# A change to a kernel

A Trainium2 kernel in raw Bass. Each change is traced through the code before it is run; then its result is given, and at the end why.

## The inputs

The reference program's inputs, by name, type and shape:

~~~text
x: float32 [10000, 512]
src: int32 [2500]
dst: int32 [2500]
L0_gnn_W: float32 [512, 512]
L0_gnn_b: float32 [512]
L0_mix_W_in: float32 [512, 512]
L0_mix_b_in: float32 [512]
L0_mix_Wq: float32 [64, 32]
L0_mix_Wk: float32 [64, 32]
L0_mix_Wv: float32 [64, 64]
L0_mix_W_out: float32 [512, 512]
L0_mix_b_out: float32 [512]
L0_ffn_Wg: float32 [512, 8]
L0_ffn_W1: float32 [8, 512, 32]
L0_ffn_b1: float32 [8, 32]
L0_ffn_W2: float32 [8, 32, 512]
L0_ffn_b2: float32 [8, 512]
L0_ffn_ln_g: float32 [512]
L0_ffn_ln_b: float32 [512]
L0_ffn_out_g: float32 [512]
L0_ffn_out_b: float32 [512]
~~~

## The kernel

This version passes the check below. Parts that the changes do not touch are left out, as marked.

~~~python
from contextlib import ExitStack
import concourse.bass as bass
from concourse import mybir
ALU = mybir.AluOpType
ACT = mybir.ActivationFunctionType
AX = mybir.AxisListType
F32 = mybir.dt.float32
F16 = mybir.dt.float16
I32 = mybir.dt.int32
U32 = mybir.dt.uint32
ROP = bass.bass_isa.ReduceOp
P = 128
N, D = 10000, 512
# ... lines 14 to 16 left out
EXPERTS, HID = 8, 32
HC = EXPERTS * HID
ZC = HC + EXPERTS
# ... lines 20 to 25 left out
EPS = 1e-5
ACT_SCALE = 1024.0
W_TOP = 2.0 ** 14
EXP_MASK = 0x7F800000
SPARE = P
class Tile:
    def __init__(self, base, unroll=1, j=None):
        self.base, self.unroll, self.j = base, unroll, j
        self.n = base if j is None else j * unroll + base
    def slot(self, ring):
        return self.base % ring
    def uses(self, ring):
        if self.j is None:
            return self.base // ring
        return self.j * (self.unroll // ring) + self.base // ring
    def rows(self):
        return TAIL if self.j is None and self.base == TILES - 1 else P
def over_tiles(eng, unroll, stages):
    ahead, behind = max(o for o, _ in stages), min(o for o, _ in stages)
    start = unroll * -(-(unroll - behind) // unroll)
    count = (TILES - 1 - ahead - start) // unroll
    def peeled(lo, hi):
        for s in range(lo, hi):
            for o, body in stages:
                if 0 <= s + o < TILES:
                    body(Tile(s + o))
    peeled(-ahead, start)
    with eng.Fori(0, count) as j:
        for c in range(unroll):
            for o, body in stages:
                body(Tile(start + c + o, unroll, j))
    peeled(start + count * unroll, TILES - behind)
def stand_alone(eng):
    eng.nop(nofuse=True)
class Mem:
    def __init__(self, nc, stack, lasting):
        self.nc, self.stack, self.lasting, self.own = nc, stack, lasting, []
    def sb(self, name, shape, dt=F32):
        return self.stack.enter_context(self.nc.sbuf_tensor(name, shape, dt))
# ... lines 65 to 74 left out
    def sems(self, name, n):
        return [self.sem(f"{name}{i}") for i in range(n)]
# ... lines 77 to 80 left out
    def sb(self, name, shape, dt=F32):
        count = 1
        for n in shape[1:]:
            count *= n
        words = -(-count * (2 if dt == F16 else 4) // 4)
        view = self.flat[0:shape[0], self.at:self.at + words]
        self.at += words
        if dt != F32:
            view = view.bitcast(dt)
        if len(shape) == 3:
            view = view.rearrange("p (a b) -> p a b", a=shape[1])
        if len(shape) == 4:
            view = view.rearrange("p (a b c) -> p a b c", a=shape[1], b=shape[2])
        return view
class Chain:
    def __init__(self, eng, sem):
        self.eng, self.sem, self.n = eng, sem, 0
# ... lines 98 to 102 left out
def split(own, nc, jobs):
    for hi, lo, value, scale in jobs:
        own.do(nc.vector.tensor_scalar(hi, value, scale, None, ALU.mult))
    own.settle()
    for hi, lo, value, scale in jobs:
        own.do(nc.vector.scalar_tensor_tensor(lo, value, scale, hi, ALU.mult, ALU.subtract))
def power_of_two(nc, out, value):
    return nc.vector.tensor_scalar(out.bitcast(I32), value.bitcast(I32), EXP_MASK, None, ALU.bitwise_and)
def prepare(nc, keep, src, dst, W_gnn, W_in, b_in, Wq, Wk, dinv_table, y_table):
    with ExitStack() as st:
# ... lines 113 to 159 left out
        with nc.Block() as block:
# ... lines 161 to 185 left out
            def _(sp):
# ... lines 187 to 193 left out
                sp.dma_start(y_table[N:N + SPARE, :], zero[:]).then_inc(spare_out, 16)
# ... lines 195 to 258 left out
            def _(dve):
                own = Chain(dve, dve_own)
                own.do(nc.vector.memset(keep.bias16[:], 0.0))
                own.do(nc.vector.memset(keep.ones_b[:], ACT_SCALE))
# ... lines 263 to 282 left out
                nc.vector.tensor_scalar(deg[:], ps_d[:, 0:TILES], 1.0, None, ALU.add).then_inc(deg_ok, 1)
                dve.wait_ge(dstrow_in, 16)
                dve.wait_ge(earlier_ok, 1)
                for j in range(ETILES):
                    own.do(nc.vector.scalar_tensor_tensor(junk[:], dstrow[:, j * P:(j + 1) * P],
                                                          keep.dstf[:, j:j + 1], earlier[:], ALU.is_equal,
                                                          ALU.mult, accum_out=prev[:, j:j + 1]))
                    own.settle()
                own.do(nc.vector.tensor_scalar(prev[:], prev[:], 0.0, None, ALU.is_gt))
                own.do(nc.vector.tensor_scalar(move[:], keep.dstf[:], -1.0, spare[:], ALU.mult, ALU.add))
# ... lines 293 to 295 left out
                own.do(nc.vector.tensor_tensor(move[:], move[:], keep.dstf[:], ALU.add))
# ... lines 297 to 321 left out
                own.do(nc.vector.tensor_scalar(keep.unscale[:], pow2[:], 1.0 / (W_TOP * ACT_SCALE), None, ALU.mult))
# ... lines 323 to 335 left out
def first_pass(nc, keep, x, h_table, y_table):
    with ExitStack() as st:
        m = Mem(nc, st, keep.lasting)
        X, R = 4, 2
# ... lines 340 to 354 left out
        x_in = m.sems("a_x_in", X)
        y_out = m.sems("a_y_out", X)
        h_out = m.sems("a_h_out", R)
        (stats_ok, mv_ok, var_ok, rstd_ok, mean_ok, xn_ok, xT_ps, xT_hi_ok, xT_lo_ok, qk_ps, h_ps, k_ok, kmax_ok,
         top_ok, less_ok, exp_ok, total_ok, recip_ok, q_ok, q_ps, qT_hi_ok, qT_lo_ok, h_ok, y_ok) = (
            m.sem("a_" + n) for n in (
                "stats_ok", "mv_ok", "var_ok", "rstd_ok", "mean_ok", "xn_ok", "xT_ps", "xT_hi_ok", "xT_lo_ok",
                "qk_ps", "h_ps", "k_ok", "kmax_ok", "top_ok", "less_ok", "exp_ok", "total_ok", "recip_ok", "q_ok",
                "q_ps", "qT_hi_ok", "qT_lo_ok", "h_ok", "y_ok"))
        def heads(ap):
            return ap.rearrange("p (h s) -> p h s", h=HEADS)
        with nc.Block() as block:
            @block.sync
            def _(sp):
                def load(t):
                    if t.base >= X:
                        sp.wait_ge(y_out[t.slot(X)], 16 * t.uses(X))
                    r = t.rows()
                    sp.dma_start(xb[0:r, t.slot(X), :], x[bass.ds(t.n * P, r), :]).then_inc(x_in[t.slot(X)], 16)
                def store(t):
                    r = t.rows()
                    sp.wait_ge(h_ok, t.n + 1)
                    sp.dma_start(h_table[bass.ds(t.n * P, r), :], hb[0:r, t.slot(R), :]
                                 ).then_inc(h_out[t.slot(R)], 16)
                    sp.wait_ge(y_ok, t.n + 1)
                    sp.dma_start(y_table[bass.ds(t.n * P, r), :], xb[0:r, t.slot(X), :]
                                 ).then_inc(y_out[t.slot(X)], 16)
                over_tiles(sp, X, [(3, load), (0, store)])
# ... lines 383 to 387 left out
            def _(pool):
                def rstd(t):
                    b = t.slot(R)
                    pool.wait_ge(mv_ok, t.n + 1)
                    stand_alone(pool)
                    nc.gpsimd.tensor_scalar(var[:, b], mv[:, b, 1:2], EPS, ACT_SCALE ** -2, ALU.add, ALU.mult
                                            ).then_inc(var_ok, 1)
                    nc.gpsimd.tensor_copy(keep.mean[:, bass.ds(t.n, 1)], mv[:, b, 0:1]).then_inc(mean_ok, 1)
                    pool.wait_ge(var_ok, t.n + 1)
                    nc.gpsimd.tensor_tensor(keep.rstd[:, bass.ds(t.n, 1)], var[:, b], keep.mhalf[:], ALU.pow
                                            ).then_inc(rstd_ok, 1)
                over_tiles(pool, X, [(2, rstd)])
            @block.vector
            def _(dve):
                def norm(t):
# ... lines 403 to 406 left out
                    nc.vector.tensor_scalar(xn[:, t.slot(R), :], xb[:, t.slot(X), :],
                                            keep.mean[:, bass.ds(t.n, 1)], keep.rstd[:, bass.ds(t.n, 1)],
                                            ALU.subtract, ALU.mult).then_inc(xn_ok, 1)
                def statistics(t):
                    dve.wait_ge(x_in[t.slot(X)], 16 * (t.uses(X) + 1))
                    nc.vector.bn_stats(stats[:, t.slot(R), :], xb[:, t.slot(X), :]).then_inc(stats_ok, 1)
                def aggregate(t):
# ... lines 414 to 416 left out
                    stand_alone(dve)
# ... lines 418 to 444 left out
                def totals(t):
                    dve.wait_ge(exp_ok, t.n + 1)
                    nc.vector.tensor_reduce(total[:, t.slot(R), :], heads(qb[:, t.slot(R), :]), AX.X, ALU.add
# ... lines 448 to 457 left out
                def low_q(t):
                    dve.wait_ge(qT_hi_ok, t.n + 1)
                    nc.vector.scalar_tensor_tensor(keep.qT_lo[:, t.n, :], ps_q[:, t.slot(R), 0:QC], ACT_SCALE,
                                                   keep.qT_hi[:, t.n, :], ALU.mult, ALU.subtract
                                                   ).then_inc(qT_lo_ok, 1)
                def self_loop(t):
                    dve.wait_ge(h_ok, t.n + 1)
                    nc.vector.scalar_tensor_tensor(xb[:, t.slot(X), :], hb[:, t.slot(R), :],
                                                   keep.dinv[:, bass.ds(t.n, 1)], xb[:, t.slot(X), :],
                                                   ALU.mult, ALU.add).then_inc(y_ok, 1)
                over_tiles(dve, X, [(1, norm), (-1, row_max), (-1, less_max), (2, statistics), (-1, column_max),
# ... lines 469 to 471 left out
            def _(act):
# ... lines 473 to 478 left out
                def keep_k(t):
                    act.wait_ge(less_ok, t.n + 1)
                    nc.scalar.activation(keep.k[:, t.n, :], ps_qk[:, t.slot(R), QC:2 * QC], ACT.Identity,
                                         scale=keep.unscale[:, 0:1]).then_inc(k_ok, 1)
                def exponent(t):
                    b = t.slot(R)
                    act.wait_ge(less_ok, t.n + 1)
                    nc.scalar.activation(qb[:, b, :], qb[:, b, :], ACT.Exp, scale=keep.unscale[:, 0:1]
                                         ).then_inc(exp_ok, 1)
                def high_q(t):
                    act.wait_ge(q_ps, t.n + 1)
                    nc.scalar.activation(keep.qT_hi[:, t.n, :], ps_q[:, t.slot(R), 0:QC], ACT.Copy,
                                         scale=ACT_SCALE).then_inc(qT_hi_ok, 1)
                def h_rows(t):
                    b = t.slot(R)
                    act.wait_ge(h_ps, t.n + 1)
                    if t.base >= R:
                        act.wait_ge(h_out[b], 16 * t.uses(R))
                        act.wait_ge(y_ok, t.n + 1 - R)
                    nc.scalar.activation(hb[:, b, :], ps_h[:, b, :], ACT.Identity,
                                         scale=keep.hcoef[:, bass.ds(t.n, 1)]).then_inc(h_ok, 1)
                over_tiles(act, X, [(-1, keep_k), (-1, exponent), (0, h_rows), (1, high_half), (-2, high_q)])
            @block.tensor
            def _(pe):
                def parts(b):
                    return ((xT_hi, keep.w_hi), (xT_lo, keep.w_hi), (xT_hi, keep.w_lo))
                def h_product(t):
                    b = t.slot(R)
                    pe.wait_ge(xT_lo_ok, t.n + 1)
                    if t.base >= R:
                        pe.wait_ge(h_ok, t.n + 1 - R)
# ... lines 510 to 543 left out
                over_tiles(pe, X, [(0, h_product), (1, transposes), (0, qk_product), (-1, q_transposes)])
def second_pass(nc, keep, x, dst, h_table, y_table, dinv_table):
    with ExitStack() as st:
        m = Mem(nc, st, keep.lasting)
        X, R = 4, 2
# ... lines 549 to 566 left out
        x_in = m.sems("b_x_in", X)
# ... lines 568 to 575 left out
        def etile(t):
            return t.uses(X)
        with nc.Block() as block:
            @block.sync
            def _(sp):
# ... lines 581 to 583 left out
                def load(t):
# ... lines 585 to 587 left out
                    sp.dma_start(xb[0:r, t.slot(X), :], x[bass.ds(t.n * P, r), :]).then_inc(x_in[t.slot(X)], 16)
                over_tiles(sp, X, [(3, load)])
            @block.gpsimd
            def _(pool):
# ... lines 592 to 594 left out
                def gather(t):
# ... lines 596 to 601 left out
                    for n, table in enumerate((keep.src, keep.dst)):
                        nc.gpsimd.tensor_copy(index[:, n:n + 1], table[:, bass.ds(j, 1)]).then_inc(index_ok, 1)
                    pool.wait_ge(index_ok, j * 2 + 2)
                    stand_alone(pool)
                    pool.indirect_dma_start(hsrc[:], None, h_table, bass.IndirectOffsetOnAxis(
                        index[:, 0:1], 0)).then_inc(hsrc_in, 16)
                    stand_alone(pool)
                    pool.indirect_dma_start(dst_dinv[:], None, dinv_table, bass.IndirectOffsetOnAxis(
                        index[:, 1:2], 0)).then_inc(dinv_in, 16)
                def scatter(t):
# ... lines 612 to 617 left out
                    nc.gpsimd.tensor_copy(index[:, 2:3], keep.target[:, bass.ds(j, 1)]).then_inc(target_ok, 1)
                    pool.wait_ge(target_ok, j + 1)
                    stand_alone(pool)
                    pool.indirect_dma_start(y_table, bass.IndirectOffsetOnAxis(index[:, 2:3], 0), msg[:], None,
                                            compute_op=ALU.add).then_inc(added, 16)
                def add_up(t):
# ... lines 624 to 626 left out
                    nc.gpsimd.tensor_tensor(kacc[0:r, :], kacc[0:r, :], kb[0:r, t.slot(R), :], ALU.add
                                            ).then_inc(kacc_ok, 1)
                over_tiles(pool, X, [(2, gather), (0, add_up), (-2, scatter)])
                pool.wait_ge(added, 16 * ETILES)
            @block.vector
            def _(dve):
                nc.vector.memset(ln_act[:], 8.317766166719343).then_inc(ln_ok, 1)
                dve.wait_ge(kmax_ready, 1)
                def norm(t):
                    dve.wait_ge(x_in[t.slot(X)], 16 * (t.uses(X) + 1))
                    r = t.rows()
                    nc.vector.tensor_scalar(xb[0:r, t.slot(X), :], xb[0:r, t.slot(X), :],
                                            keep.mean[0:r, bass.ds(t.n, 1)], keep.rstd[0:r, bass.ds(t.n, 1)],
# ... lines 640 to 666 left out
                def same_target(t):
# ... lines 668 to 674 left out
                    nc.vector.tensor_scalar(same[:], dstrow[:, bass.ds(j * P, P)], keep.dstf[:, bass.ds(j, 1)],
                                            None, ALU.is_equal).then_inc(same_ok, 1)
                over_tiles(dve, X, [(1, less_max), (1, norm), (1, same_target), (0, high_k), (0, low_x),
                                    (0, low_k)])
                dve.wait_ge(ksum_ps, 1)
                nc.vector.tensor_scalar(keep.rk[:], ps_s[:, 0:2], ACT_SCALE, None, ALU.mult).then_inc(rk_ok, 1)
# ... lines 681 to 689 left out
            def _(act):
                act.wait_ge(ln_ok, 1)
                def exponent(t):
# ... lines 693 to 695 left out
                    nc.scalar.activation(kb[0:r, b, :], kb[0:r, b, :], ACT.Exp, bias=ln_act[0:r]).then_inc(exp_ok, 1)
# ... lines 697 to 703 left out
                def message(t):
# ... lines 705 to 711 left out
                    nc.scalar.activation(msg[:], ps_e[:], ACT.Identity, scale=dst_dinv[:]).then_inc(msg_ok, 1)
                over_tiles(act, X, [(1, exponent), (1, high_x), (-1, message)])
            @block.tensor
            def _(pe):
# ... lines 716 to 735 left out
                over_tiles(pe, X, [(0, products), (0, sum_edges)])
# ... lines 737 to 741 left out
def fold(nc, keep, f, W_in, b_in, Wv, W_out, b_out, gnn_b, Wg, W1, b1, W2, b2, ln_g, ln_b, out_g, out_b):
    with ExitStack() as st:
# ... lines 744 to 754 left out
        w1 = m.sb("f_w1", [P, KD, ZC])
        w1g = m.sb("f_w1g", [P, KD, ZC])
# ... lines 757 to 767 left out
        scale = m.sb("f_scale", [P, 4])
# ... lines 769 to 774 left out
        ps_z = m.ps("fp_z", [P, D])
# ... lines 776 to 780 left out
        sem = {n: m.sem("f_" + n) for n in names}
        with nc.Block() as block:
            @block.sync
            def _(sp):
# ... lines 785 to 792 left out
                sp.dma_start(w1[:, :, HC:ZC], Wg.rearrange("(k p) e -> p k e", p=P)).then_inc(sem["w1_in"], 16)
# ... lines 794 to 798 left out
            def _(act):
# ... lines 800 to 812 left out
                act.dma_start(f.zbias[:, 0:HC], b1.rearrange("e j -> (e j)").rearrange("(a n) -> a n", a=1)
                              .to_broadcast([P, HC])).then_inc(sem["b1_in"], 16)
                for v, tile in ((out_g, f.gain), (out_b, f.offset)):
# ... lines 816 to 831 left out
            def _(pool):
                nc.gpsimd.memset(wv[:], 0.0).then_inc(sem["wv_filled"], 1)
                nc.gpsimd.memset(f.zbias[:], 0.0).then_inc(sem["filled"], 1)
# ... lines 835 to 843 left out
            def _(pe):
# ... lines 845 to 864 left out
                for k in range(KD):
                    last = nc.tensor.matmul(ps_z[:, 0:ZC], lbB[:, k, :], w1[:, k, :], start=(k == 0),
# ... lines 867 to 885 left out
            def _(dve):
# ... lines 887 to 909 left out
                own.do(nc.vector.tensor_tensor(f.zbias[:], ps_z[:, 0:ZC], f.zbias[:], ALU.add))
                own.settle()
                nc.vector.tensor_reduce(peak[:, 4:5], f.zbias[:], AX.X, ALU.max, apply_absolute_value=True
# ... lines 913 to 915 left out
                for j in range(PAIRS):
                    for h in range(2):
# ... lines 918 to 920 left out
                        nc.vector.tensor_scalar(u[rows, j, at:at + SLICE], ps_u[rows, src_at:src_at + SLICE],
                                                bcol[rows, j:j + 1], None, ALU.add).then_inc(sem["u_ok"], 1)
                dve.wait_ge(sem["row_in"], 32)
                own.do(nc.vector.tensor_tensor(row[:, 0, :], row[:, 0, :], row[:, 1, :], ALU.add))
# ... lines 925 to 927 left out
                own.do(nc.vector.tensor_tensor(mm[0:SLICE, 0, :], mm[0:SLICE, 0, :], row[:, 0, :], ALU.add))
                own.settle()
                nc.vector.tensor_reduce(peak[:, 0:1], mm[:], AX.XY, ALU.max, apply_absolute_value=True
                                        ).then_inc(sem["peaks_ok"], 1)
                dve.wait_ge(sem["peaks_ok"], 5)
                nc.vector.tensor_scalar(peak[:], peak[:], 1e-25, None, ALU.max).then_inc(sem["peaks_ok"], 1)
                dve.wait_ge(sem["peak_all_ok"], 1)
                own.do(nc.vector.tensor_copy(bound[:, 0:2], peak_all[:, 0:2]))
                own.do(nc.vector.scalar_tensor_tensor(bound[:, 2:3], peak_all[:, 1:2], float(D), peak_all[:, 4:5],
                                                      ALU.mult, ALU.add))
                own.settle()
                own.do(power_of_two(nc, pow2[:, 0:3], bound[:, 0:3]))
                own.settle()
                own.do(nc.vector.reciprocal(scale[:, 0:3], pow2[:, 0:3]))
                own.settle()
                own.do(nc.vector.tensor_scalar(scale[:, 0:3], scale[:, 0:3], W_TOP, None, ALU.mult))
                own.settle()
                own.do(nc.vector.tensor_scalar(bound[:, 3:4], peak_all[:, 3:4], scale[:, 2:3], 1.0 / ACT_SCALE,
                                               ALU.mult, ALU.mult))
                own.settle()
                own.do(nc.vector.tensor_tensor(bound[:, 3:4], bound[:, 3:4], peak_all[:, 2:3], ALU.max))
                own.settle()
                own.do(power_of_two(nc, pow2[:, 3:4], bound[:, 3:4]))
                own.settle()
                own.do(nc.vector.reciprocal(scale[:, 3:4], pow2[:, 3:4]))
                own.settle()
                own.do(nc.vector.tensor_scalar(scale[:, 3:4], scale[:, 3:4], W_TOP, None, ALU.mult))
                own.settle()
                own.do(nc.vector.tensor_scalar(b2scale[:], scale[:, 3:4], scale[:, 2:3], 1.0 / ACT_SCALE,
                                               ALU.mult, ALU.mult))
                own.do(nc.vector.tensor_scalar(f.hscale[:], scale[:, 2:3], 1.0 / ACT_SCALE, None, ALU.mult))
                own.do(nc.vector.tensor_scalar(f.m_unscale[:], pow2[:, 0:1], 1.0 / (W_TOP * ACT_SCALE), None,
                                               ALU.mult))
                own.do(nc.vector.tensor_scalar(f.z_unscale[:], pow2[:, 1:2], 1.0 / (W_TOP * ACT_SCALE), None,
                                               ALU.mult))
                own.do(nc.vector.tensor_scalar(f.o_unscale[:], pow2[:, 2:3], pow2[:, 3:4],
                                               ACT_SCALE / (W_TOP * W_TOP), ALU.mult, ALU.mult))
                own.settle()
                split(own, nc, [(f.m_hi[:, c, :], f.m_lo[:, c, :], mm[:, c, :], scale[:, 0:1]) for c in range(2)]
                      + [(f.w1_hi[:, k, :], f.w1_lo[:, k, :], w1g[:, k, :], scale[:, 1:2]) for k in range(KD)]
                      + [(f.w2_hi[:, c, :], f.w2_lo[:, c, :], w2[:, c, :], scale[:, 3:4]) for c in range(2)])
                own.settle()
                nc.vector.tensor_scalar(b2_hi[:], b2t[:], b2scale[0:EXPERTS], None, ALU.mult
                                        ).then_inc(sem["b2_ok"], 1)
                dve.wait_ge(sem["b2_ok"], 1)
                nc.vector.scalar_tensor_tensor(b2_lo[:], b2t[:], b2scale[0:EXPERTS], b2_hi[:], ALU.mult,
                                               ALU.subtract).then_inc(sem["b2_ok"], 1)
                dve.wait_ge(sem["b2_ok"], 2)
        m.clear_sems()
# ... lines 977 to 989 stand in the diff
        hb = m.sb("c_h", [P, R, HC])
        hT_hi = m.sb("c_hT_hi", [P, R, HC], F16)
        hT_lo = m.sb("c_hT_lo", [P, R, HC], F16)
        conf3 = m.sb("c_conf3", [P, R, 3, EXPERTS], F16)
# ... lines 994 to 1001 stand in the diff
        var2 = m.sb("c_var2", [P, R, 1])
        rs1 = m.sb("c_rs1", [P, R, 2])
        rs2 = m.sb("c_rs2", [P, R, 1])
# ... lines 1005 to 1011 stand in the diff
        conf = m.sb("c_conf", [P, R, 3, EXPERTS])
        hconf = m.sb("c_hconf", [P, R, EXPERTS])
        ps_a = m.ps("cp_a", [P, R, D])
        ps_x = m.ps("cp_x", [P, D])
        ps_z = m.ps("cp_z", [P, D])
# ... lines 1017 to 1045 stand in the diff
            def _(pe):
                def attention(t):
                    b = t.slot(R)
                    if t.base >= R:
                        pe.wait_ge(sem["x1_ok"], t.n + 1 - R)
                    for c in range(2):
                        for n, (qs, ms) in enumerate(((keep.qT_hi, f.m_hi), (keep.qT_lo, f.m_hi),
                                                      (keep.qT_hi, f.m_lo))):
                            last = nc.tensor.matmul(ps_a[:, b, :], qs[:, t.n, c * P:(c + 1) * P], ms[:, c, :],
                                                    start=(c == 0 and n == 0), stop=(c == 1 and n == 2))
                    last.then_inc(sem["a_ps"], 1)
                def x2_transposes(t):
                    pe.wait_ge(sem["x2_ok"], t.n + 1)
                    if t.base >= 1:
                        pe.wait_ge(sem["xT_lo_ok"], t.n)
                    for k in range(KD):
                        last = nc.tensor.transpose(ps_x[:, k * P:(k + 1) * P],
                                                   x2[:, t.slot(X), k * P:(k + 1) * P], keep.ident[:])
                    last.then_inc(sem["xT_ps"], 1)
                def first_layer(t):
                    b = t.slot(R)
                    pe.wait_ge(sem["xT_lo_ok"], t.n + 1)
                    if t.base >= 1:
                        pe.wait_ge(sem["z_ok"], t.n)
                    for k in range(KD):
                        for n, (xs, ws) in enumerate(((xT_hi, f.w1_hi), (xT_lo, f.w1_hi), (xT_hi, f.w1_lo))):
                            last = nc.tensor.matmul(ps_z[:, 0:ZC], xs[:, b, k * P:(k + 1) * P], ws[:, k, :],
                                                    start=(k == 0 and n == 0), stop=(k == KD - 1 and n == 2))
                    last.then_inc(sem["z_ps"], 1)
                def h_transposes(t):
                    b = t.slot(R)
                    pe.wait_ge(sem["conf3_ok"], t.n + 1)
                    if t.base >= 1:
                        pe.wait_ge(sem["hT_lo_ok"], t.n)
                        pe.wait_ge(sem["confT_ok"], t.n)
                    nc.tensor.transpose(ps_c[:, 0:P], conf3[:, b].rearrange("p a e -> p (a e)"), f.ident16[:])
                    pe.wait_ge(sem["h_ok"], t.n + 1)
                    for c in range(2):
                        last = nc.tensor.transpose(ps_h[:, c * P:(c + 1) * P], hb[:, b, c * P:(c + 1) * P],
                                                   keep.ident[:])
                    last.then_inc(sem["hT_ps"], 1)
                def second_layer(t):
                    b = t.slot(R)
                    pe.wait_ge(sem["hT_lo_ok"], t.n + 1)
                    pe.wait_ge(sem["confT_ok"], t.n + 1)
                    if t.base >= R:
                        pe.wait_ge(sem["t_ok"], t.n + 1 - R)
                    nc.tensor.matmul(ps_o[:, b, :], confT[:, b, :], f.b2s[:], start=True, stop=False)
                    for c in range(2):
                        for n, (hs, ws) in enumerate(((hT_hi, f.w2_hi), (hT_lo, f.w2_hi), (hT_hi, f.w2_lo))):
# ... lines 1096 to 1112 stand in the diff
                    b = t.slot(R)
                    dve.wait_ge(sem["xT_hi_ok"], t.n + 1)
                    nc.vector.tensor_tensor(xT_lo[:, b, :], ps_x[:], xT_hi[:, b, :], ALU.subtract
                                            ).then_inc(sem["xT_lo_ok"], 1)
                def hidden(t):
                    b = t.slot(R)
                    dve.wait_ge(sem["z_ps"], t.n + 1)
# ... lines 1120 to 1126 stand in the diff
                    dve.wait_ge(sem["z_ok"], t.n + 1)
                    stand_alone(dve)
                    nc.vector.max(best[:, b, :], zb[:, b, HC:ZC]).then_inc(sem["best_ok"], 1)
                    dve.wait_ge(sem["best_ok"], t.n + 1)
                    stand_alone(dve)
                    nc.vector.max_index(best_at[:, b, :], best[:, b, :], zb[:, b, HC:ZC]
                                        ).then_inc(sem["best_at_ok"], 1)
                def confidence(t):
                    b = t.slot(R)
                    dve.wait_ge(sem["share_ok"], t.n * 3 + 3)
                    for n in range(2):
                        nc.vector.tensor_scalar(conf[:, b, n, :], f.iota[:], gate[:, b, n:n + 1],
                                                gate[:, b, 4 + n:5 + n], ALU.is_equal, ALU.mult
                                                ).then_inc(sem["picked_ok"], 1)
                    dve.wait_ge(sem["picked_ok"], t.n * 2 + 2)
                    nc.vector.tensor_tensor(conf[:, b, 2, :], conf[:, b, 0, :], conf[:, b, 1, :], ALU.add
                                            ).then_inc(sem["conf_ok"], 1)
                    dve.wait_ge(sem["conf_ok"], t.n + 1)
                    nc.vector.tensor_scalar(hconf[:, b, :], conf[:, b, 2, :], f.hscale[:], None, ALU.mult
                                            ).then_inc(sem["hconf_ok"], 1)
                    if t.base >= R:
                        dve.wait_ge(sem["hT_ps"], t.n + 1 - R)
                    nc.vector.tensor_copy(conf3[:, b, 0:3:2, :],
                                          conf[:, b, 2, :].unsqueeze(1).to_broadcast([P, 2, EXPERTS])
                                          ).then_inc(sem["conf_hi_ok"], 1)
                    dve.wait_ge(sem["conf_hi_ok"], t.n + 1)
                    nc.vector.tensor_tensor(conf3[:, b, 1, :], conf[:, b, 2, :], conf3[:, b, 0, :], ALU.subtract
                                            ).then_inc(sem["conf3_ok"], 1)
                def weigh(t):
                    b = t.slot(R)
                    dve.wait_ge(sem["gelu_ok"], t.n + 1)
                    dve.wait_ge(sem["hconf_ok"], t.n + 1)
                    nc.vector.tensor_tensor(hb[:, b, :].rearrange("p (e j) -> p e j", e=EXPERTS),
                                            hb[:, b, :].rearrange("p (e j) -> p e j", e=EXPERTS),
                                            hconf[:, b, :].unsqueeze(2).to_broadcast([P, EXPERTS, HID]),
                                            ALU.mult).then_inc(sem["h_ok"], 1)
                def low_h(t):
                    b = t.slot(R)
                    dve.wait_ge(sem["hT_hi_ok"], t.n + 1)
                    nc.vector.tensor_tensor(hT_lo[:, b, :], ps_h[:, 0:HC], hT_hi[:, b, :], ALU.subtract
                                            ).then_inc(sem["hT_lo_ok"], 1)
                def add_experts(t):
                    q, b = t.slot(X), t.slot(R)
                    dve.wait_ge(sem["o_ps"], t.n + 1)
                    nc.vector.scalar_tensor_tensor(x2[:, q, :], ps_o[:, b, :], f.o_unscale[:], x2[:, q, :],
                                                   ALU.mult, ALU.add, accum_out=sum2[:, b]
                                                   ).then_inc(sem["t_ok"], 1)
                def gain(t):
                    b = t.slot(R)
                    dve.wait_ge(sem["n_ok"], t.n + 1)
                    nc.vector.tensor_tensor(nb[:, b, :], nb[:, b, :], f.gain[:], ALU.mult
                                            ).then_inc(sem["gained_ok"], 1)
                def finish(t):
                    b, q = t.slot(R), t.slot(X)
                    dve.wait_ge(sem["gained_ok"], t.n + 1)
                    dve.wait_ge(sem["offset_ok"], t.n + 1)
                    if t.base >= R:
# ... lines 1184 to 1191 stand in the diff
                    b, q = t.slot(R), t.slot(X)
                    act.wait_ge(sem["shift1_ok"], t.n + 1)
                    if t.base >= X:
                        act.wait_ge(sem["n_ok"], t.n + 1 - X)
                    nc.scalar.activation(x2[:, q, :], x1[:, q, :], ACT.Identity, bias=shift1[:, b],
                                         scale=rs1[:, b, 0:1]).then_inc(sem["x2_ok"], 1)
                def norm2(t):
                    b, q = t.slot(R), t.slot(X)
                    act.wait_ge(sem["shift2_ok"], t.n + 1)
                    if t.base >= R:
                        act.wait_ge(sem["o_ok"], t.n + 1 - R)
                    nc.scalar.activation(nb[:, b, :], x2[:, q, :], ACT.Identity, bias=shift2[:, b],
# ... lines 1204 to 1216 stand in the diff
                    act.wait_ge(sem["xT_ps"], t.n + 1)
                    if t.base >= R:
                        act.wait_ge(sem["z_ps"], t.n + 1 - R)
                    nc.scalar.activation(xT_hi[:, b, :], ps_x[:], ACT.Copy).then_inc(sem["xT_hi_ok"], 1)
                def gelu(t):
                    b = t.slot(R)
                    act.wait_ge(sem["z_ok"], t.n + 1)
                    if t.base >= R:
                        act.wait_ge(sem["hT_ps"], t.n + 1 - R)
                    nc.scalar.activation(hb[:, b, :], zb[:, b, 0:HC], ACT.Gelu_apprx_tanh
                                         ).then_inc(sem["gelu_ok"], 1)
                def tanh(t):
                    b = t.slot(R)
                    act.wait_ge(sem["gap_ok"], t.n + 1)
                    nc.scalar.activation(gate[:, b, 3:4], gate[:, b, 2:3], ACT.Tanh, scale=0.5
                                         ).then_inc(sem["tanh_ok"], 1)
                def high_h(t):
                    b = t.slot(R)
                    act.wait_ge(sem["hT_ps"], t.n + 1)
                    if t.base >= R:
# ... lines 1237 to 1276 stand in the diff
                    g = gate[:, b, :]
                    pool.wait_ge(sem["best_ok"], t.n + 1)
                    nc.gpsimd.tensor_tensor(g[:, 2:3], best[:, b, 0:1], best[:, b, 1:2], ALU.subtract
                                            ).then_inc(sem["gap_ok"], 1)
                    pool.wait_ge(sem["best_at_ok"], t.n + 1)
                    stand_alone(pool)
                    nc.gpsimd.tensor_copy(g[:, 0:2], best_at[:, b, 0:2]).then_inc(sem["share_ok"], 1)
                    pool.wait_ge(sem["tanh_ok"], t.n + 1)
                    half = ACT_SCALE / 2
                    stand_alone(pool)
                    nc.gpsimd.tensor_scalar(g[:, 4:5], g[:, 3:4], half, half, ALU.mult, ALU.add
# ... lines 1288 to 1322 stand in the diff
            out_g, out_b, out):
    h_table = nc.dram_tensor("h_table", [N, D], F32).ap()
    y_table = nc.dram_tensor("y_table", [N + SPARE, D], F32).ap()
    dinv_table = nc.dram_tensor("dinv_table", [TILES * P, 1], F32).ap()
    keep, f = Namespace(), Namespace()
    with ExitStack() as st:
        keep.lasting = st.enter_context(ExitStack())
        m = Mem(nc, st, keep.lasting)
        keep.ident = m.sb("ident", [P, P])
        keep.mhalf = m.sb("mhalf", [P, 1])
        keep.one = m.sb("one", [P, 1])
        keep.src = m.sb("src_t", [P, ETILES], I32)
        keep.dst = m.sb("dst_t", [P, ETILES], I32)
        keep.dstf = m.sb("dst_f", [P, ETILES])
        keep.target = m.sb("target", [P, ETILES], I32)
        keep.mean = m.sb("mean", [P, TILES])
        keep.rstd = m.sb("rstd", [P, TILES])
        keep.dinv = m.sb("dinv", [P, TILES])
        keep.hcoef = m.sb("hcoef", [P, TILES])
        keep.unscale = m.sb("unscale", [P, 2])
        keep.kmax = m.sb("kmax", [P, QC])
        keep.rk = m.sb("rk", [P, 2])
        keep.qT_hi = m.sb("qT_hi", [P, TILES, QC], F16)
        keep.qT_lo = m.sb("qT_lo", [P, TILES, QC], F16)
        keep.g = m.sb("g", [P, 2, D])
        with ExitStack() as st2:
            keep.k = Mem(nc, st2, keep.lasting).sb("k_logits", [P, TILES, QC])
            with ExitStack() as st3:
                w3 = Mem(nc, st3, keep.lasting)
                keep.w_hi = w3.sb("w_hi", [P, KD, 2 * D], F16)
                keep.w_lo = w3.sb("w_lo", [P, KD, 2 * D], F16)
                keep.ones_b = w3.sb("ones_b", [64, P], F16)
                keep.bias16 = w3.sb("bias16", [64, D], F16)
                prepare(nc, keep, src, dst, gnn_W, W_in, b_in, Wq, Wk, dinv_table, y_table)
                first_pass(nc, keep, x, h_table, y_table)
            second_pass(nc, keep, x, dst, h_table, y_table, dinv_table)
        f.zbias = m.sb("zbias", [P, ZC])
        f.gain = m.sb("gain", [P, D])
        f.offset = m.sb("offset", [P, D])
        f.b2s = m.sb("b2s", [3 * EXPERTS, D], F16)
        f.ident16 = m.sb("ident16", [P, P], F16)
        f.iota = m.sb("iota8", [P, EXPERTS])
        f.hscale = m.sb("hscale", [P, 1])
        f.mhalf2 = m.sb("mhalf2", [P, 2])
        f.m_unscale = m.sb("m_unscale", [P, 1])
        f.z_unscale = m.sb("z_unscale", [P, 1])
        f.o_unscale = m.sb("o_unscale", [P, 1])
        f.m_hi = m.sb("m_hi", [P, 2, D], F16)
        f.m_lo = m.sb("m_lo", [P, 2, D], F16)
        f.w1_hi = m.sb("w1_hi", [P, KD, ZC], F16)
        f.w1_lo = m.sb("w1_lo", [P, KD, ZC], F16)
# ... lines 1374 to 1376 left out
        third_pass(nc, keep, f, y_table, out)
# ... lines 1378 to 1395 left out
~~~

## The check

Each version is built for the chip and then run in the instruction-level simulator with its race detector on. The run must end, and the outputs must be finite and agree with the reference within bounds. A version can fail by a data race, a semaphore race, a deadlock, NaN or inf, wrong values, a read of memory that it has not written, or a refusal by the build. The simulator fills memory that was never written with NaN and refuses most reads of bytes that still belong to an earlier tile.

## Change 1, to the kernel above

~~~diff
--- before.py
+++ after.py
@@ -977,13 +977,13 @@
 def third_pass(nc, keep, f, y_table, out):
     with ExitStack() as st:
         m = Mem(nc, st, keep.lasting)
-        X, R = 6, 2
-        yb = m.sb("c_y", [P, X, D])
+        X, Y, R = 8, 4, 2
+        yb = m.sb("c_y", [P, Y, D])
         x1 = m.sb("c_x1", [P, X, D])
         x2 = m.sb("c_x2", [P, X, D])
         ob = m.sb("c_o", [P, R, D])
         nb = m.sb("c_n", [P, R, D])
-        square = m.sb("c_square", [P, D])
+        square = m.sb("c_square", [P, 2, D])
         xT_hi = m.sb("c_xT_hi", [P, R, D], F16)
         xT_lo = m.sb("c_xT_lo", [P, R, D], F16)
         zb = m.sb("c_z", [P, R, ZC])
@@ -994,8 +994,6 @@
         confT = m.sb("c_confT", [3 * EXPERTS, R, P], F16)
         sum1 = m.sb("c_sum1", [P, R, 1])
         sum2 = m.sb("c_sum2", [P, R, 1])
-        mean1 = m.sb("c_mean1", [P, R, 1])
-        mean2 = m.sb("c_mean2", [P, R, 1])
         ssq1 = m.sb("c_ssq1", [P, R, 1])
         ssq2 = m.sb("c_ssq2", [P, R, 1])
         var1 = m.sb("c_var1", [P, R, 2])
@@ -1005,7 +1003,7 @@
         shift1 = m.sb("c_shift1", [P, R, 1])
         shift2 = m.sb("c_shift2", [P, R, 1])
         ratio = m.sb("c_ratio", [P, R, 1])
-        rz = m.sb("c_rz", [P, R, 1])
+        rz = m.sb("c_rz", [P, Y, 1])
         best = m.sb("c_best", [P, R, 8])
         best_at = m.sb("c_best_at", [P, R, 8], U32)
         gate = m.sb("c_gate", [P, R, 8])
@@ -1017,29 +1015,29 @@
         ps_h = m.ps("cp_h", [P, D])
         ps_c = m.ps("cp_c", [3 * EXPERTS, 2 * D], F16)
         ps_o = m.ps("cp_o", [P, R, D])
-        y_in = m.sems("c_y_in", X)
+        y_in = m.sems("c_y_in", Y)
         out_done = m.sems("c_out", R)
-        names = ("a_ps", "x1_ok", "mean1_ok", "ssq1_ok", "var1_ok", "rs1_ok", "shift1_ok", "ratio_ok", "rz_ok",
+        names = ("a_ps", "x1_ok", "ssq1_ok", "var1_ok", "rs1_ok", "shift1_ok", "ratio_ok", "rz_ok",
                  "x2_ok", "xT_ps", "xT_hi_ok", "xT_lo_ok", "z_ps", "z_ok", "best_ok", "best_at_ok", "gelu_ok",
                  "gap_ok", "tanh_ok", "share_ok", "picked_ok", "conf_ok", "hconf_ok", "conf_hi_ok", "conf3_ok",
-                 "h_ok", "hT_ps", "hT_hi_ok", "hT_lo_ok", "confT_ok", "o_ps", "t_ok", "mean2_ok", "ssq2_ok",
+                 "h_ok", "hT_ps", "hT_hi_ok", "hT_lo_ok", "confT_ok", "o_ps", "t_ok", "ssq2_ok",
                  "var2_ok", "rs2_ok", "shift2_ok", "n_ok", "gained_ok", "offset_ok", "o_ok")
         sem = {n: m.sem("c_" + n) for n in names}
         with nc.Block() as block:
             @block.sync
             def _(sp):
                 def load(t):
-                    if t.base >= X:
-                        sp.wait_ge(sem["x1_ok"], t.n + 1 - X)
+                    if t.base >= Y:
+                        sp.wait_ge(sem["x1_ok"], t.n + 1 - Y)
                     r = t.rows()
-                    sp.dma_start(yb[0:r, t.slot(X), :], y_table[bass.ds(t.n * P, r), :]
-                                 ).then_inc(y_in[t.slot(X)], 16)
+                    sp.dma_start(yb[0:r, t.slot(Y), :], y_table[bass.ds(t.n * P, r), :]
+                                 ).then_inc(y_in[t.slot(Y)], 16)
                 def store(t):
                     r = t.rows()
                     sp.wait_ge(sem["o_ok"], t.n + 1)
                     sp.dma_start(out[bass.ds(t.n * P, r), :], ob[0:r, t.slot(R), :]
                                  ).then_inc(out_done[t.slot(R)], 16)
-                over_tiles(sp, X, [(5, load), (-3, store)])
+                over_tiles(sp, X, [(6, load), (-4, store)])
                 for q in range(R):
                     sp.wait_ge(out_done[q], 16 * len(range(q, TILES, R)))
             @block.tensor
@@ -1096,17 +1094,17 @@
                             last = nc.tensor.matmul(ps_o[:, b, :], hs[:, b, c * P:(c + 1) * P], ws[:, c, :],
                                                     start=False, stop=(c == 1 and n == 2))
                     last.then_inc(sem["o_ps"], 1)
-                over_tiles(pe, X, [(0, first_layer), (1, x2_transposes), (2, attention), (-1, second_layer),
-                                   (0, h_transposes)])
+                over_tiles(pe, X, [(0, first_layer), (1, x2_transposes), (-1, h_transposes), (-2, second_layer),
+                                   (4, attention)])
             @block.vector
             def _(dve):
                 def add_attention(t):
                     q, b = t.slot(X), t.slot(R)
                     dve.wait_ge(sem["a_ps"], t.n + 1)
-                    dve.wait_ge(y_in[q], 16 * (t.uses(X) + 1))
+                    dve.wait_ge(y_in[t.slot(Y)], 16 * (t.uses(Y) + 1))
                     if t.base >= X:
                         dve.wait_ge(sem["o_ok"], t.n + 1 - X)
-                    nc.vector.scalar_tensor_tensor(x1[:, q, :], ps_a[:, b, :], f.m_unscale[:], yb[:, q, :],
+                    nc.vector.scalar_tensor_tensor(x1[:, q, :], ps_a[:, b, :], f.m_unscale[:], yb[:, t.slot(Y), :],
                                                    ALU.mult, ALU.add, accum_out=sum1[:, b]
                                                    ).then_inc(sem["x1_ok"], 1)
                 def low_x2(t):
@@ -1120,7 +1118,7 @@
                     dve.wait_ge(sem["rz_ok"], t.n + 1)
                     if t.base >= R:
                         dve.wait_ge(sem["gelu_ok"], t.n + 1 - R)
-                    nc.vector.scalar_tensor_tensor(zb[:, b, :], ps_z[:, 0:ZC], rz[:, b], f.zbias[:], ALU.mult,
+                    nc.vector.scalar_tensor_tensor(zb[:, b, :], ps_z[:, 0:ZC], rz[:, t.slot(Y)], f.zbias[:], ALU.mult,
                                                    ALU.add).then_inc(sem["z_ok"], 1)
                 def two_best(t):
                     b = t.slot(R)
@@ -1184,8 +1182,9 @@
                         dve.wait_ge(out_done[b], 16 * t.uses(R))
                     nc.vector.tensor_tensor(ob[:, b, :], x1[:, q, :], nb[:, b, :], ALU.add
                                             ).then_inc(sem["o_ok"], 1)
-                over_tiles(dve, X, [(-1, low_h), (-2, add_experts), (0, hidden), (0, two_best), (-3, gain),
-                                    (0, confidence), (0, weigh), (2, add_attention), (1, low_x2), (-3, finish)])
+                over_tiles(dve, X, [(-1, confidence), (-1, weigh), (0, hidden), (0, two_best), (1, low_x2),
+                                    (-1, low_h), (-2, add_experts), (-4, gain), (3, add_attention),
+                                    (-4, finish)])
             @block.scalar
             def _(act):
                 def norm1(t):
@@ -1204,13 +1203,21 @@
                                          scale=rs2[:, b]).then_inc(sem["n_ok"], 1)
                 def square1(t):
                     b, q = t.slot(R), t.slot(X)
-                    act.wait_ge(sem["mean1_ok"], t.n + 1)
-                    nc.scalar.activation(square[:], x1[:, q, :], ACT.Square, bias=mean1[:, b],
+                    act.wait_ge(sem["x1_ok"], t.n + 1)
+                    if t.base >= R:
+                        act.wait_ge(sem["var1_ok"], (t.n + 1 - R) * 2)
+                    if t.base >= 1:
+                        act.wait_ge(sem["ssq1_ok"], t.n)
+                    nc.scalar.activation(square[:, 0], x1[:, q, :], ACT.Square, bias=sum1[:, b], scale=-float(D),
                                          accum_out=ssq1[:, b]).then_inc(sem["ssq1_ok"], 1)
                 def square2(t):
                     b, q = t.slot(R), t.slot(X)
-                    act.wait_ge(sem["mean2_ok"], t.n + 1)
-                    nc.scalar.activation(square[:], x2[:, q, :], ACT.Square, bias=mean2[:, b],
+                    act.wait_ge(sem["t_ok"], t.n + 1)
+                    if t.base >= R:
+                        act.wait_ge(sem["var2_ok"], t.n + 1 - R)
+                    if t.base >= 1:
+                        act.wait_ge(sem["ssq2_ok"], t.n)
+                    nc.scalar.activation(square[:, 1], x2[:, q, :], ACT.Square, bias=sum2[:, b], scale=-float(D),
                                          accum_out=ssq2[:, b]).then_inc(sem["ssq2_ok"], 1)
                 def high_x2(t):
                     b = t.slot(R)
@@ -1237,40 +1244,34 @@
                         act.wait_ge(sem["o_ps"], t.n + 1 - R)
                     nc.scalar.activation(hT_hi[:, b, :], ps_h[:, 0:HC], ACT.Copy).then_inc(sem["hT_hi_ok"], 1)
                     nc.scalar.activation(confT[:, b, :], ps_c[:, 0:P], ACT.Copy).then_inc(sem["confT_ok"], 1)
-                over_tiles(act, X, [(-1, high_h), (1, norm1), (-3, norm2), (0, gelu), (0, tanh), (-2, square2),
-                                    (1, high_x2), (2, square1)])
+                over_tiles(act, X, [(1, norm1), (2, square1), (1, high_x2), (-1, high_h), (0, gelu), (-4, norm2),
+                                    (0, tanh), (-3, square2)])
             @block.gpsimd
             def _(pool):
-                def mean_1(t):
-                    b = t.slot(R)
-                    pool.wait_ge(sem["x1_ok"], t.n + 1)
-                    if t.base >= R:
-                        pool.wait_ge(sem["ssq1_ok"], t.n + 1 - R)
-                    stand_alone(pool)
-                    nc.gpsimd.tensor_scalar(mean1[:, b], sum1[:, b], -1.0 / D, 0.0, ALU.mult, ALU.add
-                                            ).then_inc(sem["mean1_ok"], 1)
                 def rstd1(t):
                     b = t.slot(R)
                     pool.wait_ge(sem["ssq1_ok"], t.n + 1)
                     if t.base >= R:
                         pool.wait_ge(sem["x2_ok"], t.n + 1 - R)
-                        pool.wait_ge(sem["z_ok"], t.n + 1 - R)
+                    if t.base >= Y:
+                        pool.wait_ge(sem["z_ok"], t.n + 1 - Y)
                     stand_alone(pool)
                     small = ACT_SCALE ** -2
-                    nc.gpsimd.tensor_scalar(var1[:, b, 0:1], ssq1[:, b], small / D, EPS * small, ALU.mult, ALU.add
+                    nc.gpsimd.tensor_scalar(var1[:, b, 0:1], ssq1[:, b], small / D ** 3, EPS * small, ALU.mult, ALU.add
                                             ).then_inc(sem["var1_ok"], 1)
-                    nc.gpsimd.tensor_scalar(var1[:, b, 1:2], ssq1[:, b], (1 + EPS) * small / D, EPS * EPS * small,
+                    nc.gpsimd.tensor_scalar(var1[:, b, 1:2], ssq1[:, b], (1 + EPS) * small / D ** 3, EPS * EPS * small,
                                             ALU.mult, ALU.add).then_inc(sem["var1_ok"], 1)
                     pool.wait_ge(sem["var1_ok"], t.n * 2 + 2)
                     nc.gpsimd.tensor_tensor(rs1[:, b, :], var1[:, b, :], f.mhalf2[:], ALU.pow
                                             ).then_inc(sem["rs1_ok"], 1)
                     pool.wait_ge(sem["rs1_ok"], t.n + 1)
-                    nc.gpsimd.tensor_tensor(shift1[:, b], mean1[:, b], rs1[:, b, 0:1], ALU.mult
+                    stand_alone(pool)
+                    nc.gpsimd.tensor_scalar(shift1[:, b], sum1[:, b], rs1[:, b, 0:1], -1.0 / D, ALU.mult, ALU.mult
                                             ).then_inc(sem["shift1_ok"], 1)
                     nc.gpsimd.tensor_scalar(ratio[:, b], rs1[:, b, 1:2], rs1[:, b, 0:1], var1[:, b, 0:1],
                                             ALU.mult, ALU.mult).then_inc(sem["ratio_ok"], 1)
                     pool.wait_ge(sem["ratio_ok"], t.n + 1)
-                    nc.gpsimd.tensor_tensor(rz[:, b], ratio[:, b], f.z_unscale[:], ALU.mult
+                    nc.gpsimd.tensor_tensor(rz[:, t.slot(Y)], ratio[:, b], f.z_unscale[:], ALU.mult
                                             ).then_inc(sem["rz_ok"], 1)
                 def shares(t):
                     b = t.slot(R)
@@ -1288,35 +1289,27 @@
                                             ).then_inc(sem["share_ok"], 1)
                     nc.gpsimd.tensor_scalar(g[:, 5:6], g[:, 3:4], -half, half, ALU.mult, ALU.add
                                             ).then_inc(sem["share_ok"], 1)
-                def mean_2(t):
-                    b = t.slot(R)
-                    pool.wait_ge(sem["t_ok"], t.n + 1)
-                    if t.base >= R:
-                        pool.wait_ge(sem["ssq2_ok"], t.n + 1 - R)
-                    stand_alone(pool)
-                    nc.gpsimd.tensor_scalar(mean2[:, b], sum2[:, b], -1.0 / D, 0.0, ALU.mult, ALU.add
-                                            ).then_inc(sem["mean2_ok"], 1)
                 def rstd2(t):
                     b = t.slot(R)
                     pool.wait_ge(sem["ssq2_ok"], t.n + 1)
                     if t.base >= R:
                         pool.wait_ge(sem["n_ok"], t.n + 1 - R)
                     stand_alone(pool)
-                    nc.gpsimd.tensor_scalar(var2[:, b], ssq2[:, b], 1.0 / D, EPS * ACT_SCALE ** 2, ALU.mult,
+                    nc.gpsimd.tensor_scalar(var2[:, b], ssq2[:, b], 1.0 / D ** 3, EPS * ACT_SCALE ** 2, ALU.mult,
                                             ALU.add).then_inc(sem["var2_ok"], 1)
                     pool.wait_ge(sem["var2_ok"], t.n + 1)
                     nc.gpsimd.tensor_tensor(rs2[:, b], var2[:, b], keep.mhalf[:], ALU.pow
                                             ).then_inc(sem["rs2_ok"], 1)
                     pool.wait_ge(sem["rs2_ok"], t.n + 1)
-                    nc.gpsimd.tensor_tensor(shift2[:, b], mean2[:, b], rs2[:, b], ALU.mult
+                    stand_alone(pool)
+                    nc.gpsimd.tensor_scalar(shift2[:, b], sum2[:, b], rs2[:, b], -1.0 / D, ALU.mult, ALU.mult
                                             ).then_inc(sem["shift2_ok"], 1)
                 def offset(t):
                     q = t.slot(X)
                     pool.wait_ge(sem["x2_ok"], t.n + 1)
                     nc.gpsimd.tensor_tensor(x1[:, q, :], x1[:, q, :], f.offset[:], ALU.add
                                             ).then_inc(sem["offset_ok"], 1)
-                over_tiles(pool, X, [(-2, mean_2), (-1, offset), (0, shares), (-2, rstd2), (2, mean_1),
-                                     (2, rstd1)])
+                over_tiles(pool, X, [(-4, rstd2), (0, offset), (2, rstd1), (0, shares)])
 class Namespace:
     pass
 def program(nc, x, src, dst, gnn_W, gnn_b, W_in, b_in, Wq, Wk, Wv, W_out, b_out, Wg, W1, b1, W2, b2, ln_g, ln_b,
~~~

### Trace

1. The hunks in order.
 - Buffers: `X, Y, R = 8, 4, 2`. `yb` and `rz` take Y slots, `square` takes two halves, x1 and x2 take eight slots, and mean1 and mean2 go.
 - Semaphores: `y_in` has Y entries; mean1_ok and mean2_ok go.
 - sync: load reuses slots by Y, with offsets (6, load), (-4, store).
 - PE: new stage order; attention runs at +4, h_transposes at -1, second_layer at -2.
 - DVE: Y slots for yb and rz; confidence and weigh at -1, add_attention at +3, gain and finish at -4.
 - ACT: squares use `bias=sum`, `scale=-float(D)`, with new waits on var1_ok/var2_ok and the previous ssq; norm2 at -4, square2 at -3.
 - Pool: mean_1 and mean_2 go, divisors become D ** 3, shifts read sum1/sum2 directly; stages are rstd2 -4, offset 0, rstd1 +2, shares 0.

2. Arithmetic. Square now gives (sum - D·x)², which is D²·(x - mean)². Summed over D columns it is D³·var, and `small / D ** 3` and `1.0 / D ** 3` undo that. `sum1 * rs1 * (-1/D)` is -mean·rs, as before. For x near 5·1024 in x2 the square is near 7e12 and the row sum near 4e15, finite in fp32. Values are right.

3. Operands. ACT bias is a [P,1] fp32 SBUF operand. The Pool shift takes a [P,1] pointer scalar plus an immediate, all in SBUF. `square[:, 0]` is [P, D]. Legal.

4. Space. yb goes from 12 to 8 KiB, x1 and x2 from 12 to 16 KiB each, square from 2 to 4 KiB: about 6 KiB more per partition. k_logits, the largest tensor of the earlier passes, has left its ExitStack by then. PSUM is unchanged at 2+1+1+1+1+2 = 8 banks. No refusal is visible.

5. Loops. TILES is 79. With unroll 8 and behind -4, start = 8·ceil(12/8) = 16; for DVE ahead is 3, so count = (78-3-16)//8 = 7. Slot arithmetic needs 8 divisible by 8, 4 and 2, which holds. The last steps are peeled up to 79+4. Closed.

6. Deadlock? At step s, PE first_layer(s) needs xT_lo(s) from DVE step s-1. x2_transposes(s+1) needs norm1(s+1), which needs shift1(s+1) from Pool step s-1. DVE confidence(s-1) needs shares(s-1) of the previous Pool step. h_transposes(s-1) needs weigh(s-1), early in DVE step s. high_h(s-1) follows it, then low_h. gelu(s) needs hidden(s), which comes before low_h on DVE. norm2(s-4) needs rstd2(s-4), the first Pool stage, whose ssq2 comes from ACT step s-1. rstd1(s+2) needs square1(s+2), second in ACT step s. shares(s) needs tanh(s), which waits only for gap_ok(s) and earlier ACT work. attention(s+4) needs x1_ok of tile s+2, from DVE step s-1. load(s+6) needs x1 of s+2. No cycle.

7. Reuse of yb and rz. load(t) waits `x1_ok` for tile t-4, the reader of that slot; rstd1(t) waits `z_ok` for t-4 before overwriting rz. Both closed.

8. Reuse of ssq and square. square1(t) waits `(t.n + 1 - R) * 2` on var1_ok, both reads for tile t-2, and ssq1_ok of t-1 for the scratch. square2(t) waits var2_ok of t-2 and ssq2_ok of t-1. Closed.

9. The moved reads: sum1. Pool now reads `sum1[:, b]` in the shift1 line, late in rstd1(t-2). Does add_attention(t), which overwrites that slot, wait for it? add_attention(t) is at DVE step t-3, after low_x2(t-2) of the same step. low_x2(t-2) waits xT_hi_ok, which needs xT_ps, which needs x2_ok, which needs `act.wait_ge(sem["shift1_ok"], t.n + 1)`. For t = 2: step -1 runs low_x2(0) before add_attention(2). The read is ordered; closed by low_x2.

10. The same for sum2. add_experts(t) writes `accum_out=sum2[:, b]` after `dve.wait_ge(sem["o_ps"], t.n + 1)` alone. rstd2(t-2) reads the same slot in `nc.gpsimd.tensor_scalar(shift2[:, b], sum2[:, b], rs2[:, b], -1.0 / D, ...)`. What orders that read first? add_experts(t) runs at DVE step t+2; rstd2(t-2) is the first Pool stage of step t+2.
 - gain(t-2) waits n_ok of t-2, which would suffice, but at step t+2 gain (-4) stands after add_experts (-2). The latest gain before it is gain(t-3), from step t+1.
 - confidence(t+1) waits share_ok through shares(t+1), at Pool step t+1. The rstd2 in front of that is rstd2(t-3).
 - hidden(t+2) waits rz_ok of t+2, from Pool step t.
 - low_x2(t+3) needs high_x2(t+3) at ACT step t+2. Before it on ACT come square2(t-2) (step t+1) and norm1(t+3), which needs rstd1(t+3) from Pool step t+1. norm2(t-2), the waiter on shift2, comes after high_x2, high_h and gelu in step t+2.
 - low_h(t+1) needs high_h(t+1), also ahead of norm2(t-2).
 - o_ps(t) comes from second_layer(t), waiting hT_lo_ok and confT_ok of t and t_ok of t-2; PE work before it reaches back to x2_ok(t+3) and h_ok(t+1). None needs shift2(t-2).

11. Concrete case, t = 2, slot 0, peeled step 4. Pool runs rstd2(0): wait ssq2_ok ≥ 1, var2, wait, rs2, wait, then shift2 reads sum2 slot 0. DVE step 4 runs confidence(3), weigh(3), hidden(4), two_best(4), low_x2(5), low_h(3), add_experts(2), which writes sum2 slot 0. shares(3) belongs to Pool step 3, before rstd2(0). gain(0), with its n_ok ≥ 1, follows add_experts(2). The write and the read are unordered. square2(0)'s own read is safe, since it precedes high_x2(5) on ACT.

12. Was this closed before? There mean_2(t-2) fed square2 and norm2, and gain at -3 put gain(t-2) at step t+1, ahead of add_experts(t) at step t+2. Moving gain to -4 and the read to shift2 removed that cover. The Trainium skill's overview page states that engines run in parallel and synchronize only through semaphores, so Pool and DVE have no other order here.

13. Remaining slots. shift2 and rs2: rstd2 waits n_ok of t-2. shift1: waits x2_ok of t-2. x1: add_attention waits o_ok of t-8; x2: norm1 waits n_ok of t-8. gate and best: shares(t) follows best_ok(t), and two_best(t) follows confidence(t-1) on DVE. hb: gelu(t) waits hT_ps of t-2. All ordered.

14. Weighing. One fault stands: the write-after-read on sum2 between DVE add_experts(t) and Pool shift2(t-2), from t = 2 to the end. The missing order holds on every schedule, though the stored values may come out right if Pool happens to run ahead. A detector that follows semaphore order should report it before any numerical comparison; a data race is forecast.

Verdict before the run: it fails with a data race (chance of passing: 12 in 100).

### Result

The version failed with a data race.

~~~text
RaceCondition: Single-core race (core 0)
WRITE(c_sum2) without proper synchronization with prior op READ(c_sum2) which is Pool instruction #530, but this WRITE is only synchronized with Pool instructions through #527.
Prior Instruction I-7287 :  PL TensorScalarPtr out=[dt.float32@c_shift2_set:[[2, 128], [1, 1]]] in=[dt.float32@c_sum2_set:[[2, 128], [1, 1]], dt.float32@c_rs2_set:[[2, 128], [1, 1]], -0.001953125] op0=AluOpType.mult reverse0=False op1=AluOpType.mult reverse1=False apply_transpose=False is_tensor_scalar_addr=False is_scalar_tensor_tensor=False is_tensor_tensor_scan=False negate_second_output=False  update:S[c_shift2_ok]++1
Current Instruction I-5096 : DVE TensorScalarPtr wait:S[c_o_ps]>=3 out=[dt.float32@c_x2_set+1024:[[4096, 128], [1, 512]], dt.float32@c_sum2_set:[[2, 128], [1, 1]]] in=[dt.float32@cp_o_set:[[1024, 128], [1, 512]], dt.float32@o_unscale_set:[[1, 128], [1, 1]], dt.float32@c_x2_set+1024:[[4096, 128], [1, 512]]] op0=AluOpType.mult reverse0=False op1=AluOpType.add reverse1=False apply_transpose=False is_tensor_scalar_addr=False is_scalar_tensor_tensor=True is_tensor_tensor_scan=False negate_second_output=False  update:S[c_t_ok]++1
~~~

## Trying a fix

Steps 10 and 11 found this. `S[c_o_ps]>=3` and `c_x2_set+1024` mark the write as add_experts(2). READ(c_sum2), Pool #530, is tile 0's shift2 line; the write is ordered only through #527. add_experts needs its own `shift2_ok` wait, two tiles back; that also covers square2.

~~~diff
--- before.py
+++ after.py
@@ -1166,4 +1166,6 @@
                 def add_experts(t):
                     q, b = t.slot(X), t.slot(R)
+                    if t.base >= R:
+                        dve.wait_ge(sem["shift2_ok"], t.n + 1 - R)
                     dve.wait_ge(sem["o_ps"], t.n + 1)
                     nc.vector.scalar_tensor_tensor(x2[:, q, :], ps_o[:, b, :], f.o_unscale[:], x2[:, q, :],
~~~

The count `t.n + 1 - R` is reached by the Pool read of the same `sum2` slot, so the write follows it. The new risk is deadlock: at DVE step s the wait needs rstd2(s-4), first on Pool in step s, and square2(s-4), last on ACT in step s-1. Both rest on DVE work of step s-1 or earlier, so no cycle appears. `sum1` stays covered through low_x2. A second race hidden by the first remains possible. Chance of passing: 90 in 100.

The patched version passed the check.

The run passed, which confirms that the wait closes the race and adds no deadlock; the patched version was not run on a chip. The patch cures the fault and keeps the whole change. It gives up the overlap of `add_experts(t)` with Pool's `rstd2(t-2)`. Moving `gain` ahead of `add_experts` in DVE's list would also order the write, through `n_ok`; that was not run.

## Why change 1 failed

A slot may be rewritten only after its last reader, and the Trainium skill's overview page says that engines synchronize only through semaphores. Before the change, mean_2 read `sum2`, and `gain` at -3 put gain(t-2), with its wait on `n_ok`, one step ahead of add_experts(t). A chip can be harmed: if Pool is late, tile 0's shift2 takes tile 2's sum (not run).

The trace in hindsight. Step 10 decided it, and step 11 named the very pair. These numbers, recounted, hold: start 16, count 7, eight PSUM banks, about 6 KiB of growth. So does step 11's order of DVE's stages at peeled step 4. Step 4's remark on k_logits rests on sizes in left-out lines; the simulator reached this race, so the build took the failing version. Step 12's account of the old cover also holds. The patched version leaves the stage order alone and ran to the end, which agrees with step 6's finding of no cycle. Step 9 found `sum1` already ordered through low_x2; the patch does not touch `sum1`, and the run passed. The trace named no second fault, and the run showed none.

To carry over. When a mean buffer is removed and its sum is read directly by a later instruction, check that the sum's next writer is ordered after that last read, by its own wait or through a chain of others, and recount this under the new stage offsets, since a stage moved back one step can take the ordering with it.
